# A change to a kernel

A Trainium2 kernel in raw Bass for eight cores. Each change is traced through the code before it is run; then its result is given, and at the end why.

## The inputs

From the reference program:

~~~python
kernel_name = 'mk_prb_d1_jaxref_2048_5a4065'
def setup_inputs(seed: int = 0):
    np.random.seed(seed)
    _w = jnp.asarray
    def _L0_attn_setup():
        import jax, jax.numpy as jnp
        import numpy as np
        NUM_HEADS = 16
        LN_EPS = 1e-05
        def _rope(x):
            S, D = (x.shape[-2], x.shape[-1])
            rot = D // 2
            inv_freq = 1.0 / 10000.0 ** (jnp.arange(0, rot, 2, dtype=jnp.float32) / rot)
            ang = jnp.arange(S, dtype=jnp.float32)[:, None] * inv_freq[None, :]
            ang = jnp.repeat(ang, 2, axis=-1)
            cos, sin = (jnp.cos(ang), jnp.sin(ang))
            xr, xp = (x[..., :rot], x[..., rot:])
            x1, x2 = (xr[..., 0::2], xr[..., 1::2])
            rot_half = jnp.stack((-x2, x1), axis=-1).reshape(xr.shape)
            xr = xr * cos + rot_half * sin
            return jnp.concatenate([xr, xp], axis=-1)
        key = jax.random.key(seed)
        k1, k2, k3 = jax.random.split(key, 3)
        B, S, D = (4, 2048, 2048)
        X = jax.random.normal(k1, (B, S, D), dtype=jnp.float32)
        ln_w = jnp.ones((D,), dtype=jnp.float32)
        ln_b = jnp.zeros((D,), dtype=jnp.float32)
        W_in = jax.random.normal(k2, (D, 3 * D), dtype=jnp.float32) * 0.02
        W_out = jax.random.normal(k3, (D, D), dtype=jnp.float32) * 0.02
        return {'X': X, 'ln_w': ln_w, 'ln_b': ln_b, 'W_in': W_in, 'W_out': W_out}
    _L0_attn_in = _L0_attn_setup()
    def _L0_ffn_setup():
        import jax, jax.numpy as jnp
        import numpy as np
        ZERO_POINT = 128.0
        def _dequant(wq, scale):
            return (wq.astype(jnp.float32) - ZERO_POINT) * scale[:, None]
        key = jax.random.key(seed)
        ks = jax.random.split(key, 7)
        H, I = (2048, 8192)
        B, S = (2, 2048)
        hidden_state = jax.random.normal(ks[0], (B, S, H), dtype=jnp.float32)
        gate_w = jax.random.randint(ks[1], (I, H), 0, 256, dtype=jnp.int32)
        up_w = jax.random.randint(ks[2], (I, H), 0, 256, dtype=jnp.int32)
        down_w = jax.random.randint(ks[3], (H, I), 0, 256, dtype=jnp.int32)
        gate_scale = jax.random.uniform(ks[4], (I,), dtype=jnp.float32) * 0.02
        up_scale = jax.random.uniform(ks[5], (I,), dtype=jnp.float32) * 0.02
        down_scale = jax.random.uniform(ks[6], (H,), dtype=jnp.float32) * 0.02
        return {'hidden_state': hidden_state, 'gate_w': gate_w, 'gate_scale': gate_scale, 'up_w': up_w, 'up_scale': up_scale, 'down_w': down_w, 'down_scale': down_scale}
    _L0_ffn_in = _L0_ffn_setup()
    _d = {
        "L0_attn_X": _L0_attn_in["X"],
        "L0_attn_ln_w": _L0_attn_in["ln_w"],
        "L0_attn_ln_b": _L0_attn_in["ln_b"],
        "L0_attn_W_in": _L0_attn_in["W_in"],
        "L0_attn_W_out": _L0_attn_in["W_out"],
        "L0_ffn_gate_w": _L0_ffn_in["gate_w"],
        "L0_ffn_gate_scale": _L0_ffn_in["gate_scale"],
        "L0_ffn_up_w": _L0_ffn_in["up_w"],
        "L0_ffn_up_scale": _L0_ffn_in["up_scale"],
        "L0_ffn_down_w": _L0_ffn_in["down_w"],
        "L0_ffn_down_scale": _L0_ffn_in["down_scale"],
    }
    _x0 = _d["L0_attn_X"]
    _d["L0_attn_X"] = jax.random.normal(jax.random.fold_in(jax.random.key(seed), 1), (4, 2048, 2048), dtype=_x0.dtype)
    del _x0
    return _d
~~~

## The kernel

This version passes the check below. Parts that the changes do not touch are left out, as marked.

~~~python
import math
from contextlib import ExitStack
import numpy as np
import ml_dtypes
import concourse.bass as bass
import concourse.mybir as mybir
from concourse.bass_utils import run_bass_kernel_spmd
F32 = mybir.dt.float32
BF16 = mybir.dt.bfloat16
AF = mybir.ActivationFunctionType
ALU = mybir.AluOpType
AX = mybir.AxisListType
BF = ml_dtypes.bfloat16
B, S, D, NH, DH, II = 4, 2048, 2048, 16, 128, 8192
ND = D // 128
NT = S // 128
NTO = 8
NI = II // 128
NJ = 64
SCALE = 1.0 / math.sqrt(DH)
EPS = 1e-5
# ... lines 22 to 34 left out
def plan_of(p):
# ... lines 36 to 40 left out
    total, done, steps = sum(w for w, _ in work), 0.0, [[] for _ in range(64)]
# ... lines 42 to 52 left out
for _i, _item in enumerate(_ORDER):
    FILL[2 + _i * 61 // len(_ORDER)].append(_item)
LATE = [8, 9, 10, 11, 0, 12, 1, 2, 13, 3, 4, 14, 5, 6, 15, 7] + list(range(16, 32))
WHOLE = [sum(_t >= 8 for _t in LATE[:_i + 1]) for _i in range(32)]
BEGUN = [_i + 1 - WHOLE[_i] for _i in range(32)]
PRODUCTS = [(1, 4), (3, 0), (0, 3), (4, 2), (2, 1), (5, 5), (6, 6)]
CASTS = [[[] for _ in range(64)] for _ in range(7)]
for _g in range(7):
    for _q in range(8):
        CASTS[_g][1 + 2 * _q].append(("w", 24 * (_g + 1) + 16 + _q))
        if _g < 6:
            CASTS[_g][17 + 2 * _q].append(("w", 24 * (_g + 2) + _q))
            CASTS[_g][41 + 2 * _q].append(("w", 24 * (_g + 2) + 8 + _q))
    for _q in range(10 if _g < 6 else 4):
        CASTS[_g][44 + 2 * _q].append(("o", 10 * _g + _q))
PARTS = [("w", _n) for _n in range(40)] + [_part for _steps in CASTS for _step in _steps for _part in _step]
RING = {_part: _i for _i, _part in enumerate(PARTS)}
# ... lines 70 to 75 left out
LAST = [3, 3, 3, 2]
BY_VECTOR = [(1, 3, 5, 7), (0, 1, 3, 5, 7, 9, 11, 13), (1, 4, 7, 10, 13), (1, 4, 7, 10, 13)]
# ... lines 78 to 84 stand in the diff
BLOCKS = [(2, 3), (0, 1, 3), (0, 2, 3), (0,)]
STEPS = 128
# ... lines 87 to 101 stand in the diff
    DONE += [(_t, 2 * _f + 1, 4 + _t) for _t in range(4)] + [(_t, 2 * _f, _t) for _t in range(4)]
# ... lines 103 to 110 stand in the diff
        d = {}
        def din(name, shape, dtype):
            d[name] = nc.dram_tensor(name, shape, dtype, kind="ExternalInput").ap()
        din("xb", [S, D], F32)
# ... lines 115 to 129 left out
        d["accs"] = nc.dram_tensor("accs", [NTO * 128, D], F32, kind="Internal").ap()
# ... lines 131 to 134 left out
        def at(name, shape, dtype, offset):
            return nc.alloc_sbuf_tensor_at(name, shape, dtype, offset=offset)
# ... lines 137 to 140 left out
        self.rstd = at("rstd_sb", [128, NT], F32, c + 2816)
        self.nmr = at("nmr_sb", [128, NT], F32, c + 2880)
        self.r1p = at("r1p", [128, NT], F32, c + 2944)
# ... lines 144 to 152 left out
        self.sqa = at("sqa", [128, NTO], F32, c + 5120)
        self.ln2 = at("ln2", [128, NTO], F32, c + 5248)
# ... lines 155 to 160 stand in the diff
        self.km = at("km", [128, 1], F32, c + 5664)
        self.biasc = [at(f"biasc{i}", [128, 2], F32, c + 5696 + 32 * i) for i in range(2)]
# ... lines 163 to 184 left out
        self.xt = [at(f"xt{t}", [128, D], F32, o) for t, o in enumerate(xt_at)]
        self.y = [at(f"y{i}", [128, D], BF16, o) for i, o in enumerate((124672, 202496, 218880, 222976))]
        self.ctxf = at("ctxf", [128, NH * 1024], BF16, a)
# ... lines 188 to 193 stand in the diff
        self.hres = [self.hall[0][:, i, :] for i in range(16)]
# ... lines 195 to 202 left out
        self.bc = [at(f"bc{i}", [128, 8, 512], BF16, 169728 + 8192 * k) for i, k in enumerate((0, 6, 2, 3, 4, 5, 1))]
        self.x1u = at("x1u", [128, 8, 512], BF16, 104192)
# ... lines 205 to 216 stand in the diff
        self.pj = b[0:2]
# ... lines 218 to 222 left out
        self.po = b[0:4]
        sem = lambda name: st.enter_context(nc.semaphore(name))
        self.s_const = [sem(f"s_const{i}") for i in range(5)]
        self.s_cs = [sem(f"s_cs{i}") for i in range(4)]
        self.s_vconst = sem("s_vconst")
# ... lines 228 to 246 left out
        self.s_ws = [sem(f"s_ws{i}") for i in range(2)]
# ... lines 248 to 257 left out
        self.s_ms = sem("s_ms")
# ... lines 259 to 269 left out
        self.s_poe = sem("s_poe")
        self.s_po = sem("s_po")
        self.s_pf = sem("s_pf")
        self.s_pp = sem("s_pp")
        self.s_poa = sem("s_poa")
# ... lines 275 to 280 stand in the diff
        self.s_pr = sem("s_pr")
        self.s_m = sem("s_m")
# ... lines 283 to 286 left out
        self.s_h = sem("s_h")
        self.s_hd = [sem(f"s_hd{i}") for i in range(2)]
        self.s_hb = [sem(f"s_hb{i}") for i in range(7)]
        self.s_ds = [sem(f"s_ds{i}") for i in range(2)]
# ... lines 291 to 305 stand in the diff
        self.nv = 0
# ... lines 307 to 309 left out
    def sync(self, e):
        d = self.d
        self.load_x(e, 0)
        for i, (name, dst) in enumerate([("lnwc", self.lnw), ("lnbc", self.lnb), ("idf", self.idf)]):
            e.dma_start(out=dst[:, :], in_=d[name][:, :]).then_inc(self.s_const[i], 16)
# ... lines 315 to 359 left out
        for i, (name, dst) in enumerate([("gscp", self.gsc), ("uscp", self.usc)]):
# ... lines 361 to 402 left out
        e.wait_ge(self.s_po, 16)
        self.load_wob(e, 3)
        for j in range(2, NJ):
# ... lines 406 to 408 left out
        for n in range(8):
            e.wait_ge(self.s_pr, NJ - 1 if n < 4 else NJ)
# ... lines 411 to 413 left out
        e.wait_ge(self.s_m, 7 * NJ)
        for i in range(2):
            self.load_h(e, i)
        e.wait_ge(self.s_h, 64)
# ... lines 418 to 427 stand in the diff
            self.load_raw(e, n)
        for i in range(12):
            e.wait_ge(self.s_st[i], 16 * (4 if 4 <= i < 8 else 2))
    def load_x(self, e, t):
        e.dma_start(out=self.xt[t][:, :], in_=self.d["xb"][t * 128:(t + 1) * 128, :]).then_inc(self.s_ldx[t], 16)
# ... lines 433 to 437 left out
    def load_part(self, e, part):
        i, (kind, n) = RING[part], part
        if i >= 4:
            before = PARTS[i - 4]
            if before[0] == "w":
                e.wait_ge(self.s_wc, before[1] + 1)
            else:
                self.store_part(e, before)
        src = (self.d["wip"][n // 8, :, n % 8 * 512:(n % 8 + 1) * 512] if kind == "w"
               else self.d["wop"][n // 16, :, n % 16 * 512:(n % 16 + 1) * 512])
        e.dma_start(out=self.wf32[i % 4][:, :], in_=src).then_inc(self.s_wl[i % 4], 16)
    def store_part(self, e, part):
        n = part[1]
        e.wait_ge(self.s_woc, n + 1)
        e.dma_start(out=self.d["wobs"][n // 16, :, n % 16 * 512:(n % 16 + 1) * 512], in_=self.wst[n % 2][:, :]
                    ).then_inc(self.s_ws[n % 2], 16)
    def load_turns(self, e, t):
        for name, dst in (("cosp", self.cos), ("sinp", self.sin)):
# ... lines 456 to 477 left out
    def load_wob(self, e, fg):
        for q in range(2):
            e.wait_ge(self.s_ws[q], 16 * 8 * (fg + 1))
        e.dma_start(out=self.wob[fg][:, :], in_=self.d["wobs"][fg, :, :]).then_inc(self.s_wob[fg], 16)
    def load_job(self, e, j):
        if j >= 2:
            e.wait_ge(self.s_pr, j - 1)
        src = self.d["ubp" if j % 2 else "gbp"][j // 2, :, :]
        e.dma_start(out=self.wr[j % 2][:, :], in_=src).then_inc(self.s_lw[j % 2], 16)
    def spill_h(self, e, p):
        if p < 30:
            e.wait_ge(self.s_h, 2 * p + 2)
            e.dma_start(out=self.d["hs"][p - 16, :, :], in_=self.hring[p % 2][:, :]).then_inc(self.s_hd[p % 2], 16)
    def load_h(self, e, i):
        e.dma_start(out=self.hback[i][:, :], in_=self.d["hs"][i, :, :]).then_inc(self.s_hb[i // 2], 16)
    def load_ds(self, e, q):
        e.dma_start(out=self.dsc[q % 2][:, :], in_=self.d["dsp"][q, :, :]).then_inc(self.s_ds[q % 2], 16)
# ... lines 495 to 501 stand in the diff
        self.first_tensor(e)
# ... lines 503 to 506 left out
    def first_tensor(self, e):
        e.wait_ge(self.s_const[2], 16)
        e.wait_ge(self.s_bs, 2)
        for _ in range(40):
# ... lines 511 to 590 left out
    def proj_tensor(self, e, p, i, c):
# ... lines 592 to 608 left out
        if c == ND - 1:
# ... lines 610 to 616 stand in the diff
        elif j >= 2:
# ... lines 618 to 622 left out
    def attn_tensor(self, e):
        for n in range(64 * 8):
# ... lines 625 to 633 left out
            e.matmul(self.psc[n % 2][:, :], self.k2[g % 2][:, hh * 2048 + kb * 128:hh * 2048 + (kb + 1) * 128],
                     self.q2[g % 2][:, hh * 1024 + qg * 512:hh * 1024 + qg * 512 + 512],
                     start=True, stop=True).then_inc(self.s_ms, 1)
# ... lines 637 to 690 left out
    def out_tensor(self, e):
# ... lines 692 to 703 left out
        for i in range(4, 32):
# ... lines 705 to 710 left out
            first = 14 if LATE[i] < 8 else 0
            for h in range(first, NH):
                self.outproj(e, i, h, first)
    def outproj(self, e, i, h, first):
        fg, tb = LATE[i] // NTO, LATE[i] % NTO
        m = e.matmul(self.po[i % 4][:, :], self.ctxf[:, h * 1024 + tb * 128:h * 1024 + (tb + 1) * 128],
                     self.wob[fg][:, h * 512:(h + 1) * 512], start=(h == first), stop=(h == NH - 1))
        if h == NH - 1:
            m.then_inc(self.s_po, 1)
    def gate_tensor(self, e):
        e.wait_ge(self.s_bc, 5)
        for j in range(NJ):
            e.wait_ge(self.s_pr, j + 1)
            for i, (w, b) in enumerate(PRODUCTS):
# ... lines 725 to 727 left out
                elif n < 4:
                    e.wait_ge(self.s_poe, WHOLE[28 + n])
                for c in range(8):
                    m = e.matmul(self.bank[n % 8][:, :], self.wc[j % 2][:, w * 1024 + c * 128:w * 1024 + (c + 1) * 128],
                                 self.bc[b][:, c, :], start=(c == 0), stop=(c == 7))
                m.then_inc(self.s_m, 1)
# ... lines 734 to 738 left out
            e.wait_ge(self.s_c, 6 * j + {1: 4, 3: 3, 4: 6}[i])
# ... lines 740 to 749 stand in the diff
                    e.wait_ge(self.s_hb[q], 32)
            for j, (first, _, rows) in enumerate(GROUPS[g]):
                for t in range(4):
# ... lines 753 to 761 stand in the diff
            if k < 15:
                m.then_inc(self.s_sp, 1)
    def rows_of(self, k, o, size):
        if k < 8:
            return self.hall[0][:, 2 * k:2 * k + 2, o:o + size]
        if k == 8:
            return self.hall[1][:, :, o:o + size]
        return self.hall[2][:, 2 * (k - 9):2 * (k - 9) + 2, o:o + size]
# ... lines 770 to 781 stand in the diff
            e.wait_ge(self.s_ed, 32 * f + 9 + t)
        else:
            e.wait_ge(self.s_ea, 12 * f + 9 + t)
    def left(self, e, i):
        if i % 16 == 15:
            e.wait_ge(self.s_pg, self.products(i // 16 + 1))
        else:
# ... lines 789 to 818 stand in the diff
        self.first_vector(e)
# ... lines 820 to 888 left out
    def turn_vector(self, e, p, r):
# ... lines 890 to 900 left out
        dst, size = (self.q2[p % 2], 1024) if kind[0] == "Q" else (self.k2[p % 2], 2048)
# ... lines 902 to 969 left out
    def scale_vector(self, e, u):
# ... lines 971 to 977 left out
        if g < 7:
            if g >= 2:
                e.wait_ge(self.s_cd[h % 2], 16 * (g - 1))
            dst, o = self.ctx[g % 2], h % 2 * 1024 + qg * 512
        else:
# ... lines 983 to 1003 stand in the diff
        for dst, one, two, op in ((2, x1t, x2u, ALU.add), (3, x1u, x2u, ALU.subtract), (4, x2t, x1t, ALU.subtract),
                                  (5, x1t, x1u, ALU.add), (6, x2t, x2u, ALU.add))[lo:hi]:
            e.tensor_tensor(self.bc[dst][:, :, :], one[:, :, :], two[:, :, :], op).then_inc(self.s_bc, 1)
    def prep_first(self, e, j):
        wr, wc = self.wr[j % 2], self.wc[j % 2]
        e.wait_ge(self.s_lw[j % 2], 16 * (j // 2 + 1))
        if j >= 2:
            e.wait_ge(self.s_m, 7 * (j - 1))
        self.vmark(e.tensor_scalar(wc[:, 0:2048], wr[:, 2048:4096], -128.0, None, ALU.add))
        self.vmark(e.tensor_scalar(wr[:, 0:2048], wr[:, 0:2048], -128.0, None, ALU.add))
        e.wait_ge(self.s_vself, self.nv)
        e.tensor_add(wc[:, 2048:4096], wr[:, 0:2048], wc[:, 0:2048])
    def prep_second(self, e, j):
        wr, wc = self.wr[j % 2], self.wc[j % 2]
        e.tensor_add(wc[:, 4096:5120], wc[:, 0:1024], wc[:, 1024:2048])
        e.tensor_tensor(wc[:, 5120:6144], wr[:, 1024:2048], wc[:, 0:1024], ALU.subtract)
        e.tensor_tensor(wc[:, 6144:7168], wr[:, 0:1024], wc[:, 1024:2048], ALU.subtract).then_inc(self.s_pr, 1)
    def gate_vector(self, e):
        for j in range(NJ):
            p = j // 2
            b, a, x = (self.bank[(7 * j + i) % 8] for i in (1, 3, 4))
            dst = self.su if j % 2 else self.sg[p % 2]
# ... lines 1026 to 1031 left out
            e.wait_ge(self.s_m, 7 * j + 2)
            if p >= 2 - j % 2:
                e.wait_ge(self.s_h, 2 * p if j % 2 else 2 * p - 2)
            e.tensor_add(c2t, b[:, :], self.sd[:, :]).then_inc(self.s_c, 1)
            if j + 1 < NJ:
                self.prep_second(e, j + 1)
            e.wait_ge(self.s_sn, 4 * j + 2)
            e.wait_ge(self.s_m, 7 * j + 4)
# ... lines 1040 to 1042 left out
            e.tensor_tensor(c2u, c2u, b[:, :], ALU.subtract).then_inc(self.s_c, 1)
            e.wait_ge(self.s_m, 7 * j + 5)
            e.tensor_add(c1u, x[:, :], self.scg[:, :]).then_inc(self.s_c, 1)
# ... lines 1046 to 1099 stand in the diff
                e.wait_ge(self.s_pg, base + t + 1)
                self.adds(e, at[4 + t], at[4 + t], b[t])
# ... lines 1102 to 1145 stand in the diff
    def scalar(self, e):
        self.first_scalar(e)
        self.attn_scalar(e)
        self.out_scalar(e)
# ... lines 1150 to 1156 stand in the diff
        e.wait_ge(self.s_const[0], 16)
        e.wait_ge(self.s_const[1], 16)
# ... lines 1159 to 1206 left out
    def scale_scalar(self, e, t):
        e.wait_ge(self.s_mv, ORD[t] + 1)
        self.amark(e.activation(self.lnv[:, t:t + 1], self.mv[:, t:t + 1, 1], AF.Ln, bias=self.eps2_c[:, :],
                                scale=1.0 + EPS))
        e.wait_ge(self.s_aself, self.na)
        e.activation(self.sc[:, t:t + 1], self.lnv[:, t:t + 1], AF.Exp, scale=-0.5).then_inc(self.s_sc, 1)
    def row_scalar(self, e, t, size):
# ... lines 1214 to 1217 left out
        e.activation(self.xt[t][:, 0:size], self.xt[t][:, 0:size], AF.Identity, bias=self.nm[:, t:t + 1],
                     scale=self.sc[:, t:t + 1]).then_inc(self.s_xha, 1)
# ... lines 1220 to 1225 left out
    def chunks_scalar(self, e, k, cs):
        for c in cs:
            n = 16 * k + c
            e.wait_ge(self.s_tr, n + 1)
            e.activation(self.xn2[k][:, c * 512:(c + 1) * 512], self.pst[n % 4][:, :], AF.Identity,
                         bias=self.lnb[:, c:c + 1], scale=self.lnw[:, c:c + 1]).then_inc(self.s_te, 1)
    def made_scalar(self, e, kind, t):
        self.evict_scalar(e, 0, PLACE[0][kind, t])
    def evict_scalar(self, e, p, i):
        kind, t = TILES[p][i]
        n = 28 * p + i
        src = self.pj[n % 2]
# ... lines 1238 to 1250 left out
        else:
            dst, size = (self.q2[p % 2], 1024) if kind[0] == "Q" else (self.k2[p % 2], 2048)
# ... lines 1253 to 1255 left out
            e.activation(dst[0:64, size + t * 512:size + t * 512 + 512], src[64:128, :], AF.Copy).then_inc(self.s_ev, 1)
    def attn_scalar(self, e):
        for n in range(64 * 8):
            g, s, u, kb = n // 64, n % 64, n // 16, n % 16
            hh = s // 32
            e.wait_ge(self.s_ms, n + 1)
# ... lines 1262 to 1267 left out
            e.activation(self.ebig[:, kb * 512:kb * 512 + 512], self.psc[n % 2][:, :], AF.Exp,
                         bias=self.biasc[g % 2][:, hh:hh + 1], scale=SCALE).then_inc(self.s_ex, 1)
# ... lines 1270 to 1273 left out
            else:
                for k, h in FILL[s]:
                    if h == 13:
# ... lines 1277 to 1296 stand in the diff
        e.wait_ge(self.s_ae, 16 * 8)
        for r in range(2):
            e.wait_ge(self.s_const[3 + r], 16)
        for j in range(NJ):
            d, c, f, g = (self.bank[(7 * j + i) % 8] for i in (0, 2, 5, 6))
            if j:
                self.finish_scalar(e, j - 1, 3)
            e.wait_ge(self.s_m, 7 * j + 1)
            if j:
                e.wait_ge(self.s_c, 6 * (j - 1) + 3)
            e.activation(self.sd[:, :], d[:, :], AF.Copy).then_inc(self.s_sn, 1)
            if j:
                self.finish_scalar(e, j - 1, 0)
            e.wait_ge(self.s_m, 7 * j + 3)
            if j:
                e.wait_ge(self.s_ad, 2 * j)
# ... lines 1313 to 1318 stand in the diff
            e.activation(self.sf[:, :], f[:, :], AF.Copy).then_inc(self.s_sn, 1)
            e.wait_ge(self.s_m, 7 * j + 7)
            e.activation(self.scg[:, :], g[:, :], AF.Copy).then_inc(self.s_sn, 1)
        self.finish_scalar(e, NJ - 1, 3)
        self.finish_scalar(e, NJ - 1, 0)
    def finish_scalar(self, e, j, t):
        p, up = j // 2, j % 2
        dst = (self.su if up else self.sg[p % 2])[:, t * 512:(t + 1) * 512]
# ... lines 1327 to 1329 left out
            e.wait_ge(self.s_ad, 2 * j + (2 if t == 0 else 1))
# ... lines 1331 to 1372 stand in the diff
        e.dma_start(out=self.d["out"][tb * 128:(tb + 1) * 128, q * 512:(q + 1) * 512], in_=self.sums[slot][:, :]
                    ).then_inc(self.s_st[slot], 16)
    def gpsimd(self, e):
# ... lines 1376 to 1419 left out
        for j in range(NJ):
            p = j // 2
            dst = self.su if j % 2 else self.sg[p % 2]
# ... lines 1423 to 1429 left out
            if j % 2 == 0:
                continue
# ... lines 1432 to 1434 left out
            for half in (1, 0):
                e.wait_ge(self.s_f, 4 * j + (3 if half else 4))
# ... lines 1437 to 1451 stand in the diff
    def cast_part(self, e, part):
        i, (kind, n) = RING[part], part
        e.wait_ge(self.s_wl[i % 4], 16 * (i // 4 + 1))
        if kind == "o":
            if n >= 2:
                e.wait_ge(self.s_ws[n % 2], 16 * (n // 2))
# ... lines 1458 to 1463 left out
    def row_pool(self, e, t, first):
        e.wait_ge(self.s_sc, ORD[t] + 1)
        e.wait_ge(self.s_ng, ORD[t] + 1)
        e.tensor_scalar(self.xt[t][:, first:], self.xt[t][:, first:], self.ngm[:, t:t + 1], self.sc[:, t:t + 1],
                        ALU.add, ALU.mult).then_inc(self.s_xhp, 1)
# ... lines 1469 to 1518 left out
        for w, base in enumerate((0, 2048, 4096)):
# ... lines 1520 to 1524 left out
    for fg in range(4):
# ... lines 1526 to 1573 left out
~~~

## The check

Each version is built for the chip and then run in the instruction-level simulator with its race detector on. The run must end, and the outputs must be finite and agree with the reference within bounds. A version can fail by a data race, a semaphore race, a deadlock, NaN or inf, wrong values, a read of memory that it has not written, or a refusal by the build. The simulator fills memory that was never written with NaN and refuses most reads of bytes that still belong to an earlier tile. The race detector takes semaphore waits and drains, with what follows from them, as order. Queue order serves between TensorE's matmuls and transposes, except in the row-tile case below; on another engine it does not order a compute instruction's write after an earlier compute instruction's read, whatever the distance. It also counts as data races, when nothing orders them, two engines on one PSUM bank and 32-partition quadrant, reads included; two matmuls from different row tiles of one tiling mode into one bank and quadrant; and two Pool instructions in which different Q7 cores both read or both write the same 16 partitions, the cores being counted from each operand's start partition. A wait on an engine's compute instruction covers its earlier compute instructions. Most reads of SBUF or PSUM bytes last written under another tensor's name are refused, padding included.

## Change 1, to the kernel above

~~~diff
--- before.py
+++ after.py
@@ -78,7 +78,7 @@
 BY_REST = [tuple(_c for _c in range(16) if _c not in _cs) for _cs in BY_VECTOR]
 OUT = [(_n % 16 in BY_VECTOR[_n // 16], sum((_i % 16 in BY_VECTOR[_i // 16]) == (_n % 16 in BY_VECTOR[_n // 16])
                                             for _i in range(_n + 1))) for _n in range(64)]
-GROUPS = [[(0, (2, 3), (1024, 1536, "-")), (4, (3,), (0, 1024, "+"))],
+GROUPS = [[(0, (3,), (0, 1024, "+")), (4, (2, 3), (1024, 1536, "-"))],
           [(0, (1, 3), (0,)), (4, (0, 1), (0, 512, "-"))],
           [(4, (2, 0), (1536,)), (0, (0, 3), (0, 1536, "+"))],
           [(4, (0,), (512, 1536, "+"))]]
@@ -87,15 +87,12 @@
 PAIRS = list(range(16)) + [30, 31] + list(range(16, 30))
 RAW = [(_i, _b) for _i in range(STEPS) for _b in BLOCKS[_i // 16 % 4]]
 RAWS = {_x: _n for _n, _x in enumerate(RAW)}
-MADE = []
+SUMS, BY_DVE, BY_ACT = [], [], []
 for _i in range(STEPS):
-    _g, _row = _i // 16 % 4, []
-    for _j, _x in enumerate(GROUPS[_g]):
-        if len(_x[2]) == 3:
-            _by_vector = _i < 2 or (_g == 0 and _j == 1) or (_g == 3 and _i % 2 == 0)
-            _row.append((_j, "v" if _by_vector else "p"))
-    MADE.append(_row)
-COUNT = {_e: [sum(_x[1] == _e for _row in MADE[:_i + 1] for _x in _row) for _i in range(STEPS)] for _e in "vp"}
+    _group = GROUPS[_i // 16 % 4]
+    SUMS.append((SUMS[-1] if _i else 0) + sum(len(_x[2]) == 3 for _x in _group))
+    BY_DVE.append((BY_DVE[-1] if _i else 0) + any(len(_x[1]) == 2 for _x in _group))
+    BY_ACT.append((BY_ACT[-1] if _i else 0) + any(len(_x[1]) == 1 for _x in _group))
 DONE = []
 DONE_STEP = []
 for _f in range(2):
@@ -103,8 +100,8 @@
     for _t in range(4):
         DONE += [(4 + _t, 2 * _f, 4 + _t), (4 + _t, 2 * _f + 1, 8 + _t)]
     DONE_STEP += [64 * _f + _k for _k in (36, 39, 42, 45)]
-    DONE_STEP += ([64 + _k for _k in (3, 4, 5, 6, 7, 7, 8, 8, 9, 9, 10, 10)] if _f == 0 else
-                  [64 + _k for _k in (53, 55, 57, 59)] + [128] * 8)
+    DONE_STEP += [64 + _k for _k in ((-12, -10, -8, -6, 4, 5, 6, 8, 9, 10, 12, 13) if _f == 0 else
+                                     (52, 53, 54, 55, 56, 57, 58, 59, 60, 61, 62, 63))]
 class Program:
     def __init__(self, nc, st):
         self.nc = nc
@@ -155,6 +152,7 @@
         self.ngm = at("ngm", [128, NT], F32, c + 5312)
         self.eps2_c = at("eps2_c", [128, 1], F32, c + 5376)
         self.sc = at("sc", [128, NT], F32, c + 5440)
+        self.zero_point = at("zero_point", [128, 1], F32, c + 5408)
         self.nm = at("nm", [128, NT], F32, c + 5504)
         self.mx = at("mx", [128, 6], F32, c + 5568)
         self.qm = at("qm", [128, 1], F32, c + 5632)
@@ -188,6 +186,7 @@
         self.early = [at(f"early{i}", [128, 512], F32, a + 32768 + 2048 * i) for i in range(8)]
         wob_at = [145152, a + 49152, 87808, 145152]
         self.wob = [at(f"wob{i}", [128, 8192], BF16, o) for i, o in enumerate(wob_at)]
+        self.xr = [at(f"xr{i}", [128, 512], F32, o) for i, o in enumerate((112384, 114432, 227072))]
         self.xst = [at(f"xst{i}", [128, 512], F32, (161536, 136960)[i // 4] + 2048 * (i % 4)) for i in range(8)]
         self.hall = [at("hall0", [128, 16, 2048], BF16, a), at("hall1", [128, 2, 2048], BF16, 161536),
                      at("hall2", [128, 14, 2048], BF16, 169728)]
@@ -205,12 +204,13 @@
         self.x2t = at("x2t", [128, 8, 512], BF16, 128768)
         self.hback = [self.hall[2][:, i, :] for i in range(14)]
         self.raw = [at(f"raw{i}", [128, 1024], BF16, 116480 + 2048 * i) for i in range(8)]
-        self.wd = [[at(f"wd{i}{j}", [128, 1024], BF16, 87808 + 4096 * i + 2048 * j) for j in range(2)] for i in range(2)]
+        self.wd = [[at(f"wd{i}{j}", [128, 1024], BF16, o + 2048 * j) for j in range(2)]
+                   for i, o in enumerate((87808, 91904, 102144))]
         self.hd = [[at(f"hd{i}{j}", [128, 2, 512], BF16, o) for j, o in enumerate(os)]
-                   for i, os in enumerate(((96000, 98048), (100096, 157440)))]
-        self.xl = [at(f"xl{i}", [128, 512], F32, 102144 + 2048 * i) for i in range(3)]
-        self.accl = [at(f"accl{i}", [128, 512], F32, 108288 + 2048 * i) for i in range(3)]
-        self.dsc = [at(f"dsc{i}", [128, 512], F32, o) for i, o in enumerate((114432, 159488))]
+                   for i, os in enumerate(((96000, 98048), (100096, 157440), (106240, 108288)))]
+        self.xl = [at(f"xl{i}", [128, 512], F32, 110336 + 2048 * i) for i in range(3)]
+        self.dsc = [at(f"dsc{i}", [128, 512], F32, o) for i, o in enumerate((227072, 159488))]
+        self.tail = [at(f"tail{i}", [128, 512], F32, o) for i, o in enumerate((89856, 98048))]
         self.sums = [at(f"sums{i}", [128, 512], F32, 132864 + 2048 * i) for i in range(12)]
         self.bank = [nc.alloc_psum_tensor(f"bank{i}", [128, 512], F32) for i in range(8)]
         b = self.bank
@@ -275,6 +275,9 @@
         self.s_r1p = sem("s_r1p")
         self.s_as = [sem(f"s_as{i}") for i in range(8)]
         self.s_ae = sem("s_ae")
+        self.s_xr = [sem(f"s_xr{i}") for i in range(3)]
+        self.s_xn = sem("s_xn")
+        self.s_pob = sem("s_pob")
         self.s_xl = sem("s_xl")
         self.s_bc = sem("s_bc")
         self.s_lw = [sem(f"s_lw{i}") for i in range(2)]
@@ -291,15 +294,14 @@
         self.s_lr = [sem(f"s_lr{i}") for i in range(8)]
         self.s_wd = sem("s_wd")
         self.s_hv = sem("s_hv")
-        self.s_hp = sem("s_hp")
+        self.s_wa = sem("s_wa")
+        self.s_pm = sem("s_pm")
+        self.s_pu = sem("s_pu")
         self.s_sp = sem("s_sp")
         self.s_pg = sem("s_pg")
         self.s_ed = sem("s_ed")
         self.s_ea = sem("s_ea")
         self.s_lx = [sem(f"s_lx{i}") for i in range(3)]
-        self.s_la = [sem(f"s_la{i}") for i in range(3)]
-        self.s_rx = sem("s_rx")
-        self.s_ra = sem("s_ra")
         self.s_fm = sem("s_fm")
         self.s_fn = sem("s_fn")
         self.s_st = [sem(f"s_st{i}") for i in range(12)]
@@ -418,10 +420,10 @@
         for q in range(2):
             self.load_ds(e, q)
         for n in range(8, len(RAW)):
-            if n % 2 == 0 and n // 2 - 3 < 7:
-                for i in (2 * (n // 2 - 3), 2 * (n // 2 - 3) + 1):
+            if n < 14:
+                for i in (2 * (n - 7), 2 * (n - 7) + 1):
                     self.load_h(e, i)
-            if RAW[n] == (75, 2):
+            if RAW[n] == (84, 0):
                 e.wait_ge(self.s_fn, 16)
                 for q in (2, 3):
                     self.load_ds(e, q)
@@ -495,7 +497,9 @@
     def load_raw(self, e, n):
         i, b = RAW[n]
         if n >= 8:
-            e.wait_ge(self.s_wd, RAW[n - 8][0] + 1)
+            before = RAW[n - 8][0]
+            e.wait_ge(self.s_wd, BY_DVE[before])
+            e.wait_ge(self.s_wa, BY_ACT[before])
         e.dma_start(out=self.raw[n % 8][:, :], in_=self.d["dwp"][64 * (i // 64) + 16 * b + i % 16, :, :]
                     ).then_inc(self.s_lr[n % 8], 16)
     def tensor(self, e):
@@ -610,7 +614,7 @@
             m.then_inc(self.s_pj, 1)
     def norm_tensor(self, e, p, j):
         if p == 0 and j == 0:
-            e.wait_ge(self.s_vconst, 5)
+            e.wait_ge(self.s_vconst, 6)
         e.wait_ge(self.s_jn, 6 * p + j + 1)
         if p:
             e.wait_ge(self.s_nr, 6 * p + j)
@@ -740,10 +744,9 @@
     def down_tensor(self, e):
         for i in range(STEPS):
             f, g, k = i // 64, i // 16 % 4, i % 16
-            e.wait_ge(self.s_wd, i + 1)
-            e.wait_ge(self.s_hv, COUNT["v"][i])
-            if COUNT["p"][i]:
-                e.wait_ge(self.s_hp, COUNT["p"][i])
+            e.wait_ge(self.s_wa, BY_ACT[i])
+            e.wait_ge(self.s_wd, BY_DVE[i])
+            e.wait_ge(self.s_hv, SUMS[i])
             if i == 16:
                 e.wait_ge(self.s_h, 64)
                 for q in range(7):
@@ -753,9 +756,9 @@
                     if k == 0:
                         self.free_tensor(e, f, g, j, t)
                     for o in range(2):
-                        src = (self.hd[i % 2][j][:, o, t * 128:(t + 1) * 128] if len(rows) == 3
+                        src = (self.hd[i % 3][j][:, o, t * 128:(t + 1) * 128] if len(rows) == 3
                                else self.rows_of(k, rows[0] + t * 128, 128)[:, o, :])
-                        m = e.matmul(self.bank[first + t][:, :], src, self.wd[i % 2][j][:, o * 512:(o + 1) * 512],
+                        m = e.matmul(self.bank[first + t][:, :], src, self.wd[i % 3][j][:, o * 512:(o + 1) * 512],
                                      start=(k == 0 and o == 0), stop=(k == 15 and o == 1))
                     if k == 15:
                         m.then_inc(self.s_pg, 1)
@@ -770,12 +773,14 @@
     def free_tensor(self, e, f, g, j, t):
         if g == 0 and f == 0:
             self.taken_tensor(e, 7 * NJ - 8 + (t if j == 0 else 4 + t))
+        elif g == 0 and j == 0:
+            e.wait_ge(self.s_ed, 18 + 2 * t)
         elif g == 0:
-            e.wait_ge(self.s_ed, 18 + 2 * t if j == 0 else 26 + 2 * t)
+            e.wait_ge(self.s_ed, 26 + 2 * t)
         elif g == 1 and j == 0:
+            e.wait_ge(self.s_ea, 12 * f + t + 1)
+        elif g == 1:
             e.wait_ge(self.s_ed, 32 * f + t + 1)
-        elif g == 1:
-            e.wait_ge(self.s_ea, 12 * f + t + 1)
         elif g == 2 and j == 0:
             e.wait_ge(self.s_ea, 12 * f + 5 + t)
         elif g == 2:
@@ -789,30 +794,21 @@
             e.wait_ge(self.s_sp, i + 1 - i // 16)
     def products(self, n):
         return 28 * (n // 4) + 8 * (n % 4)
-    def sum_rows(self, e, i, engine):
-        k = i % 16
-        for j, by in MADE[i]:
-            if by != engine:
-                continue
-            if i < 2:
-                e.wait_ge(self.s_m, 7 * (NJ - 1))
-            else:
-                self.left(e, i - 2)
-            if i < 16 and k == 8:
-                e.wait_ge(self.s_h, 64)
-            if i < 16 and k > 8:
-                e.wait_ge(self.s_hb[k - 9], 32)
-            one, two, op = GROUPS[i // 16 % 4][j][2]
-            e.tensor_tensor(self.hd[i % 2][j][:, :, :], self.rows_of(k, one, 512), self.rows_of(k, two, 512),
-                            ALU.add if op == "+" else ALU.subtract).then_inc(self.s_hv if engine == "v" else self.s_hp, 1)
+    def room(self, e, i):
+        if i < 2:
+            e.wait_ge(self.s_m, 7 * (NJ - 1))
+        elif i == 2:
+            e.wait_ge(self.s_m, 7 * NJ)
+        else:
+            self.left(e, i - 3)
     def vmark(self, inst):
         inst.then_inc(self.s_vself, 1)
         self.nv += 1
     def vector(self, e):
         for dst, val in ((self.halves, 0.0), (self.ones_f, 1.0), (self.eps_c, EPS),
-                         (self.eps2_c, EPS * EPS)):
+                         (self.eps2_c, EPS * EPS), (self.zero_point, -128.0)):
             e.memset(dst[:, :], val).then_inc(self.s_vconst, 1)
-        e.wait_ge(self.s_vconst, 4)
+        e.wait_ge(self.s_vconst, 5)
         for h in (0, 64):
             m = e.memset(self.halves[h:h + 64, h:h + 64], 1.0)
         m.then_inc(self.s_vconst, 1)
@@ -983,21 +979,31 @@
             dst, o = self.ctxf, h * 1024 + qg * 512
         e.tensor_mul(dst[:, o:o + 512], self.pcx[u % 2][:, :], self.rb[:, :]).then_inc(self.s_cx, 1)
     def out_vector(self, e):
+        self.vmark(e.tensor_scalar(self.r1p[:, 0:NTO], self.rstd[:, 0:NTO], 1.0, None, ALU.add))
+        e.tensor_mul(self.nmr[:, 0:NTO], self.ngm[:, 0:NTO], self.rstd[:, 0:NTO]).then_inc(self.s_r1p, 1)
         self.rows_of_products(e, 0, 2)
         done = 2
-        for i in range(16):
+        for i in range(32):
             k = LATE[i]
+            e.wait_ge(self.s_po, i + 1)
             if k < 8:
-                e.wait_ge(self.s_po, i + 1)
                 e.tensor_add(self.early[k][:, :], self.po[i % 4][:, :], self.early[k][:, :]).then_inc(self.s_poa, 1)
-                if k in (0, 2, 4):
-                    self.rows_of_products(e, done, done + 1)
-                    done += 1
-        e.tensor_scalar(self.r1p[:, 0:NTO], self.rstd[:, 0:NTO], 1.0, None, ALU.add)
-        e.tensor_mul(self.nmr[:, 0:NTO], self.ngm[:, 0:NTO], self.rstd[:, 0:NTO]).then_inc(self.s_r1p, 1)
-        e.wait_ge(self.s_po, 24)
-        self.prep_first(e, 0)
-        self.prep_second(e, 0)
+                e.wait_ge(self.s_xn, i + 1)
+                e.wait_ge(self.s_poa, BEGUN[i])
+                e.tensor_add(self.early[k][:, :], self.early[k][:, :], self.xr[i % 3][:, :]).then_inc(self.s_pob, 1)
+            else:
+                n = WHOLE[i] - 1
+                if n >= 8:
+                    e.wait_ge(self.s_as[n % 8], 16 * (n // 8))
+                e.wait_ge(self.s_xn, i + 1)
+                e.tensor_add(self.xst[n % 8][:, :], self.po[i % 4][:, :], self.xr[i % 3][:, :]).then_inc(self.s_poe, 1)
+            if k in (0, 2, 4):
+                self.rows_of_products(e, done, done + 1)
+                done += 1
+            if i == 25:
+                self.prep_first(e, 0)
+            if i == 27:
+                self.prep_second(e, 0)
     def rows_of_products(self, e, lo, hi):
         e.wait_ge(self.s_xl, 64)
         x1t, x2u, x1u, x2t = self.bc[0], self.bc[1], self.x1u, self.x2t
@@ -1046,54 +1052,57 @@
             e.wait_ge(self.s_c, 6 * j + 3)
             e.tensor_tensor(c1t, c1t, x[:, :], ALU.subtract).then_inc(self.s_c, 1)
     def weights_vector(self, e, i):
-        if i < 2:
-            e.wait_ge(self.s_m, 7 * (NJ - 1))
-        else:
-            self.left(e, i - 2)
-        group = GROUPS[i // 16 % 4]
+        k, group = i % 16, GROUPS[i // 16 % 4]
+        self.room(e, i)
         for j, (_, parts, _) in enumerate(group):
-            for b in parts:
-                n = RAWS[i, b]
-                e.wait_ge(self.s_lr[n % 8], 16 * (n // 8 + 1))
-            raw, dst = [self.raw[RAWS[i, b] % 8] for b in parts], self.wd[i % 2][j]
-            if len(parts) == 1:
-                m = e.tensor_scalar(dst[:, :], raw[0][:, :], -128.0, None, ALU.add)
-            else:
-                m = e.tensor_tensor(dst[:, :], raw[0][:, :], raw[1][:, :], ALU.subtract)
-        m.then_inc(self.s_wd, 1)
-        self.sum_rows(e, i, "v")
+            if len(parts) == 2:
+                for b in parts:
+                    n = RAWS[i, b]
+                    e.wait_ge(self.s_lr[n % 8], 16 * (n // 8 + 1))
+                one, two = (self.raw[RAWS[i, b] % 8] for b in parts)
+                m = e.tensor_tensor(self.wd[i % 3][j][:, :], one[:, :], two[:, :], ALU.subtract)
+        if i // 16 % 4 < 3:
+            m.then_inc(self.s_wd, 1)
+        if i < 16 and k == 8:
+            e.wait_ge(self.s_h, 64)
+        if i < 16 and k > 8:
+            e.wait_ge(self.s_hb[k - 9], 32)
+        for j, (_, _, rows) in enumerate(group):
+            if len(rows) == 3:
+                one, two, op = rows
+                e.tensor_tensor(self.hd[i % 3][j][:, :, :], self.rows_of(k, one, 512), self.rows_of(k, two, 512),
+                                ALU.add if op == "+" else ALU.subtract).then_inc(self.s_hv, 1)
     def down_vector(self, e):
-        e.wait_ge(self.s_h, 64)
         n = 0
-        for i in range(1, STEPS + 1):
-            g = i // 16 - 1
-            if i % 16 == 1 and i > 16:
-                self.add_first(e, g)
-            if i < STEPS:
-                self.weights_vector(e, i)
-            if i % 16 == 1 and i > 16:
-                self.add_rest(e, g)
-            while n < 32 and DONE_STEP[n] == i < STEPS:
-                self.finish_vector(e, n)
+        for i in range(1, STEPS):
+            border = i % 16 == 2 and i > 16
+            if border:
+                self.add_first(e, i // 16 - 1)
+            self.weights_vector(e, i)
+            if border:
+                self.add_rest(e, i // 16 - 1)
+            while n < 32 and DONE_STEP[n] == i:
+                if n < 24:
+                    self.finish_vector(e, n)
+                else:
+                    self.before_vector(e, n)
                 n += 1
-        self.add_first(e, 7)
-        while n < 32:
-            if n == 28:
-                self.add_rest(e, 7)
-            self.finish_vector(e, n)
-            n += 1
+        for n in range(24, 32):
+            self.last_vector(e, n)
     def adds(self, e, dst, one, two, op=ALU.add):
         e.tensor_tensor(dst[:, :], one[:, :], two[:, :], op).then_inc(self.s_ed, 1)
     def add_first(self, e, n):
         f, g = n // 4, n % 4
         at, b, base = self.sums, self.bank, self.products(n)
+        if n == 0:
+            e.wait_ge(self.s_h, 64)
         if g == 0:
             for t in range(4):
                 if f:
                     e.wait_ge(self.s_st[t], 16)
                 e.wait_ge(self.s_ea, 12 * f + t + 1)
-                e.wait_ge(self.s_pg, base + t + 1)
-                self.adds(e, at[t], at[4 + t], b[t])
+                e.wait_ge(self.s_pg, base + 4 + t + 1)
+                self.adds(e, at[t], at[4 + t], b[4 + t])
         elif g == 1:
             for t in range(4):
                 e.wait_ge(self.s_ea, 12 * f + t + 1)
@@ -1102,44 +1111,67 @@
             for t in range(4):
                 e.wait_ge(self.s_ea, 12 * f + 5 + t)
                 self.adds(e, at[8 + t], at[8 + t], b[t])
-        elif g == 2:
+        elif g == 3:
+            for t in range(4):
+                e.wait_ge(self.s_pg, base + t + 1)
+                e.wait_ge(self.s_ed, 32 * f + 13 + t)
+                self.adds(e, at[4 + t], at[4 + t], b[4 + t])
+                e.wait_ge(self.s_ed, 32 * f + 18 + 2 * t)
+                self.adds(e, at[8 + t], at[8 + t], b[4 + t])
+    def add_rest(self, e, n):
+        f, g = n // 4, n % 4
+        at, b, base = self.sums, self.bank, self.products(n)
+        if g == 2:
             for t in range(4):
                 e.wait_ge(self.s_ed, 32 * f + t + 1)
                 e.wait_ge(self.s_ea, 12 * f + 9 + t)
                 self.adds(e, at[t], at[t], at[4 + t])
-        else:
-            for t in range(2):
-                self.add_last(e, f, t, base)
-    def add_rest(self, e, n):
-        f, g = n // 4, n % 4
-        at, b, base = self.sums, self.bank, self.products(n)
-        if g == 2:
             for t in range(4):
                 e.wait_ge(self.s_pg, base + 4 + t + 1)
                 e.wait_ge(self.s_ed, 32 * f + 13 + t)
                 self.adds(e, at[t], at[t], b[t])
                 e.wait_ge(self.s_ed, 32 * f + 9 + t)
                 self.adds(e, at[8 + t], at[8 + t], b[t], ALU.subtract)
-        elif g == 3:
-            for t in range(2, 4):
-                self.add_last(e, f, t, base)
-    def add_last(self, e, f, t, base):
-        at, b = self.sums, self.bank
-        e.wait_ge(self.s_pg, base + t + 1)
-        e.wait_ge(self.s_ea, 12 * f + 9 + t)
-        self.adds(e, at[4 + t], at[4 + t], b[4 + t])
-        e.wait_ge(self.s_ed, 32 * f + 18 + 2 * t)
-        self.adds(e, at[8 + t], at[8 + t], b[4 + t])
+    def summed(self, e, n):
+        f, o, slot = n // 16, n % 16, DONE[n][2]
+        t = slot % 4
+        if o < 4:
+            e.wait_ge(self.s_ed, 32 * f + 5 + t)
+        elif o < 8:
+            e.wait_ge(self.s_ed, 32 * f + 17 + 2 * t)
+        elif f == 0:
+            e.wait_ge(self.s_ed, 25 + 2 * t if slot < 8 else 26 + 2 * t)
+        else:
+            e.wait_ge(self.s_ed, 32 + (13 + t if slot < 8 else 18 + 2 * t))
     def finish_vector(self, e, n):
         _, q, slot = DONE[n]
-        f, o, t = n // 16, n % 16, slot % 4
         dst = self.sums[slot]
-        e.wait_ge(self.s_ds[q % 2], 16 * (f + 1))
-        e.wait_ge(self.s_ed, 32 * f + (5 + t if o < 4 else 17 + 2 * t if o < 8 else 25 + 2 * t if slot < 8 else 26 + 2 * t))
+        e.wait_ge(self.s_ds[q % 2], 16 * (n // 16 + 1))
+        self.summed(e, n)
         e.tensor_mul(dst[:, :], dst[:, :], self.dsc[q % 2][:, :]).then_inc(self.s_fm, 1)
-        e.wait_ge(self.s_ra, n + 1)
+        e.wait_ge(self.s_lx[n % 3], 16 * (n // 3 + 1))
         e.wait_ge(self.s_fm, n + 1)
         e.tensor_add(dst[:, :], dst[:, :], self.xl[n % 3][:, :]).then_inc(self.s_fn, 1)
+    def before_vector(self, e, n):
+        _, q, slot = DONE[n]
+        dst = self.sums[slot]
+        e.wait_ge(self.s_ds[q % 2], 16 * 2)
+        self.summed(e, n)
+        e.tensor_mul(dst[:, :], dst[:, :], self.dsc[q % 2][:, :]).then_inc(self.s_pm, 1)
+        e.wait_ge(self.s_lx[n % 3], 16 * (n // 3 + 1))
+        e.wait_ge(self.s_pm, n - 23)
+        e.tensor_add(dst[:, :], dst[:, :], self.xl[n % 3][:, :]).then_inc(self.s_pu, 1)
+    def last_vector(self, e, n):
+        _, q, slot = DONE[n]
+        dst = self.sums[slot]
+        tmp = self.tail[n % 2]
+        e.wait_ge(self.s_pg, self.products(7) + slot % 4 + 1)
+        if n >= 26:
+            e.wait_ge(self.s_fn, n - 1)
+        e.tensor_mul(tmp[:, :], self.bank[4 + slot % 4][:, :], self.dsc[q % 2][:, :]).then_inc(self.s_fm, 1)
+        e.wait_ge(self.s_pu, n - 23)
+        e.wait_ge(self.s_fm, n + 1)
+        e.tensor_add(dst[:, :], dst[:, :], tmp[:, :]).then_inc(self.s_fn, 1)
     def amark(self, inst):
         inst.then_inc(self.s_aself, 1)
         self.na += 1
@@ -1150,7 +1182,7 @@
         self.gate_scalar(e)
         self.down_scalar(e)
     def first_scalar(self, e):
-        e.wait_ge(self.s_vconst, 4)
+        e.wait_ge(self.s_vconst, 5)
         for t in range(4):
             self.scale_scalar(e, t)
             self.row_scalar(e, t, 2048 if t < 3 else 1024)
@@ -1277,20 +1309,37 @@
                         e.wait_ge(self.s_pf, k + 1)
                         e.activation(self.early[k][:, :], self.po[k % 2][:, :], AF.Copy).then_inc(self.s_pp, 1)
     def out_scalar(self, e):
+        e.wait_ge(self.s_r1p, 1)
+        e.wait_ge(self.s_ms, 512)
+        for q in range(2):
+            e.wait_ge(self.s_ws[q], 16 * 32)
+        for i in range(3):
+            self.load_xr(e, i)
+        for i in range(2):
+            self.xr_scalar(e, i)
         for i in range(32):
             t, fg = LATE[i] % NTO, LATE[i] // NTO
             dst = self.d["accs"][t * 128:(t + 1) * 128, fg * 512:(fg + 1) * 512]
+            if i + 2 < 32:
+                self.xr_scalar(e, i + 2)
             if fg == 0:
-                e.wait_ge(self.s_poa, BEGUN[i])
+                e.wait_ge(self.s_pob, BEGUN[i])
                 e.dma_start(out=dst, in_=self.early[t][:, :]).then_inc(self.s_ae, 16)
             else:
                 n = WHOLE[i] - 1
-                e.wait_ge(self.s_po, i + 1)
-                if n >= 8:
-                    e.wait_ge(self.s_as[n % 8], 16 * (n // 8))
-                e.activation(self.xst[n % 8][:, :], self.po[i % 4][:, :], AF.Copy).then_inc(self.s_poe, 1)
                 e.wait_ge(self.s_poe, n + 1)
                 e.dma_start(out=dst, in_=self.xst[n % 8][:, :]).then_inc(self.s_as[n % 8], 16)
+            if i + 3 < 32:
+                self.load_xr(e, i + 3)
+    def load_xr(self, e, i):
+        t, fg = LATE[i] % NTO, LATE[i] // NTO
+        e.dma_start(out=self.xr[i % 3][:, :], in_=self.d["xb"][t * 128:(t + 1) * 128, fg * 512:(fg + 1) * 512]
+                    ).then_inc(self.s_xr[i % 3], 16)
+    def xr_scalar(self, e, i):
+        t = LATE[i] % NTO
+        e.wait_ge(self.s_xr[i % 3], 16 * (i // 3 + 1))
+        e.activation(self.xr[i % 3][:, :], self.xr[i % 3][:, :], AF.Identity, bias=self.nmr[:, t:t + 1],
+                     scale=self.r1p[:, t:t + 1]).then_inc(self.s_xn, 1)
     def gate_scalar(self, e):
         for r in range(8):
             e.wait_ge(self.s_as[r], 16 * 3)
@@ -1313,6 +1362,9 @@
             e.activation(self.scg[:, :], c[:, :], AF.Copy).then_inc(self.s_sn, 1)
             self.finish_scalar(e, j, 2)
             self.finish_scalar(e, j, 1)
+            if j == NJ - 1:
+                self.weights_scalar(e, 0)
+                self.weights_scalar(e, 1)
             e.wait_ge(self.s_m, 7 * j + 6)
             if j:
                 e.wait_ge(self.s_ad, 2 * j - 1)
@@ -1331,42 +1383,49 @@
         scale = (self.usc if up else self.gsc)[:, 2 * p + t // 2:2 * p + t // 2 + 1]
         e.activation(dst, dst, AF.Identity if up else AF.Silu, scale=scale).then_inc(self.s_f, 1)
     def down_scalar(self, e):
-        e.wait_ge(self.s_h, 64)
         e.wait_ge(self.s_m, 7 * NJ)
-        e.wait_ge(self.s_r1p, 1)
         for n in range(3):
             self.load_rest(e, n)
-        for n in range(2):
-            self.rest_scalar(e, n)
-        for n in range(32):
-            f, o = n // 16, n % 16
-            if o == 0:
-                self.copy_scalar(e, f, 0)
-                self.copy_scalar(e, f, 1)
-            if o == 4:
-                self.copy_scalar(e, f, 2)
+        n = 0
+        for i in range(2, STEPS):
+            if i % 16 == 2 and i > 16:
+                self.copy_scalar(e, i // 64, i // 16 % 4 - 1)
+            self.weights_scalar(e, i)
+            while n < 24 and DONE_STEP[n] + 2 <= i:
+                self.store_out(e, n)
+                self.load_rest(e, n + 3)
+                n += 1
+        for n in range(27, 32):
+            self.load_rest(e, n)
+        for n in range(24, 32):
             self.store_out(e, n)
-            if n + 3 < 32:
-                self.load_rest(e, n + 3)
-            if n + 2 < 32:
-                self.rest_scalar(e, n + 2)
+    def weights_scalar(self, e, i):
+        for j, (_, parts, _) in enumerate(GROUPS[i // 16 % 4]):
+            if len(parts) == 1:
+                n = RAWS[i, parts[0]]
+                self.room(e, i)
+                e.wait_ge(self.s_lr[n % 8], 16 * (n // 8 + 1))
+                e.activation(self.wd[i % 3][j][:, :], self.raw[n % 8][:, :], AF.Identity, bias=self.zero_point[:, :]
+                             ).then_inc(self.s_wa, 1)
     def copy_scalar(self, e, f, g):
+        if g not in (0, 1, 2):
+            return
+        if f == 0 and g == 0:
+            e.wait_ge(self.s_h, 64)
         for t in range(4):
             slot, before = (4 + t, 2 * f) if g == 0 else (8 + t, f) if g == 1 else (4 + t, 2 * f + 1)
             if before:
                 e.wait_ge(self.s_st[slot], 16 * before)
-            e.wait_ge(self.s_pg, self.products(4 * f + g) + (0 if g == 2 else 4) + t + 1)
-            e.activation(self.sums[slot][:, :], self.bank[4 + t][:, :], AF.Copy).then_inc(self.s_ea, 1)
-    def rest_scalar(self, e, n):
-        tb = DONE[n][0]
-        e.wait_ge(self.s_lx[n % 3], 16 * (n // 3 + 1))
-        e.activation(self.xl[n % 3][:, :], self.xl[n % 3][:, :], AF.Identity, bias=self.nmr[:, tb:tb + 1],
-                     scale=self.r1p[:, tb:tb + 1]).then_inc(self.s_rx, 1)
+            e.wait_ge(self.s_pg, self.products(4 * f + g) + (4 if g == 1 else 0) + t + 1)
+            e.activation(self.sums[slot][:, :], self.bank[(0 if g == 0 else 4) + t][:, :], AF.Copy).then_inc(self.s_ea, 1)
     def load_rest(self, e, n):
         tb, q, _ = DONE[n]
-        for name, dst, sem in (("xb", self.xl, self.s_lx), ("accs", self.accl, self.s_la)):
-            e.dma_start(out=dst[n % 3][:, :], in_=self.d[name][tb * 128:(tb + 1) * 128, q * 512:(q + 1) * 512]
-                        ).then_inc(sem[n % 3], 16)
+        if n >= 27:
+            e.wait_ge(self.s_pu, n - 26)
+        elif n >= 3:
+            e.wait_ge(self.s_fn, n - 2)
+        e.dma_start(out=self.xl[n % 3][:, :], in_=self.d["accs"][tb * 128:(tb + 1) * 128, q * 512:(q + 1) * 512]
+                    ).then_inc(self.s_lx[n % 3], 16)
     def store_out(self, e, n):
         tb, q, slot = DONE[n]
         e.wait_ge(self.s_fn, n + 1)
@@ -1437,15 +1496,6 @@
                 o = half * 1024
                 e.tensor_mul(h[:, o:o + 1024], self.sg[p % 2][:, o:o + 1024], self.su[:, o:o + 1024]
                              ).then_inc(self.s_h, 1)
-        n = 0
-        for i in range(STEPS + 1):
-            if i < STEPS:
-                self.sum_rows(e, i, "p")
-            while n < 32 and (DONE_STEP[n] <= i + 3 and n < 26 or i == STEPS):
-                e.wait_ge(self.s_rx, n + 1)
-                e.wait_ge(self.s_la[n % 3], 16 * (n // 3 + 1))
-                e.tensor_add(self.xl[n % 3][:, :], self.xl[n % 3][:, :], self.accl[n % 3][:, :]).then_inc(self.s_ra, 1)
-                n += 1
     def cast_pool(self, e, j):
         for q in range(8):
             self.cast_part(e, ("w", 8 * j + q))
~~~

### Trace

1. The diff in order.
   - GROUPS[0] swaps its two products between banks 0-3 and 4-7.
   - MADE/COUNT give way to SUMS, BY_DVE, BY_ACT. DONE_STEP is renumbered.
   - New tiles: zero_point, xr (112384, 114432, 227072), wd and hd in three slots, xl moved, accl gone, dsc0 at 227072, tail.
   - New semaphores: s_xr, s_xn, s_pob, s_wa, s_pm, s_pu. Gone: s_hp, s_la, s_rx, s_ra.
   - Sync: load_h order, dsc reload point, load_raw waits.
   - Tensor: s_vconst 6, s_wa/s_wd/s_hv waits, modulo 3, free_tensor.
   - Vector: fifth memset, xb residual added in out_vector, no Pool row sums, the last group finished from PSUM.
   - Scalar: xr loads and affine, part-3 or part-0 weight conversion, loads of xl from accs only.
   - Pool: its down loop is removed.

2. Constants. zero_point is 4 bytes at c+5408, between eps2_c (c+5376) and sc (c+5440). Vector waits s_vconst 5 before the halves memsets add the sixth; first_scalar waits 5, norm_tensor 6. Every count has one set of increments behind it.

3. Does the GROUPS[0] swap reach every reader? copy_scalar for g == 0 reads bank[0+t] at s_pg base+t+1 into sums[4+t]. add_first reads b[4+t] at base+4+t+1. free_tensor for g=1 waits s_ea for banks 0-3 and s_ed for banks 4-7. For f=1, g=0, banks 0-3 wait s_ed 18+2t, which is the second reader in add_rest of group 2, and banks 4-7 wait 26+2t. The swap is consistent.

4. s_ed numbering. Group 0 gives 1..4, group 1 gives 5..12, group 2 gives 13..16 and then 17+2t/18+2t, group 3 gives 25+2t/26+2t. In f=1 the borders are i=18,34,...,114, so n=0..6 and the total is 32+24=56. summed() asks at most 32+18+6=56. It is reachable.

5. xr. The slot for i=3 is reloaded after scalar has waited s_pob BEGUN[0] or s_poe WHOLE[0], which is the vector add that read it. xr[0] and xr[1] run from 112384 to 116480. If wc[1] lies there (its address is left out), prep_first(1)'s wait on s_vself covers the i=31 add before wc[2048:] is written. The wc and wr addresses are not printed, so nothing rests on this.

6. r1p and nmr now come before the output loop. r1p goes through vmark and nmr increments s_r1p; a wait on nmr covers the earlier r1p. out_scalar waits s_r1p 1 before xr_scalar. Closed.

7. hd[1][1] at 157440 was first written after down_vector's wait for s_h 64. That wait is gone, and room(1) asks only s_m 441. Which gate buffer held 157440 is in lines left out, so this stays undecided.

8. Three-slot ring: room(i) for i>=3 is left(i-3), the tensor step that read wd[i%3] and hd[i%3]. At i=2 it is s_m 448. Slot reuse is covered.

9. finish_vector and loads, f=0. DONE_STEP is 36,39,42,45,52,54,56,58,68,... Scalar stores n once DONE_STEP[n]+2 <= i, then calls load_rest(n+3), which waits s_fn n+1. At n=0: vector needs xl[0] (loaded before the loop) at step 36; scalar stores at i=38. Vector's n=3 (step 45) needs the load issued after scalar i=38. This flows. The dsc reload before RAW (84, 0) waits s_fn 16, met at step 77. It flows too.

10. The end of f=1. DONE_STEP for n=16..19 is 100,103,106,109, and for n=20..31 it is 116..127. So vector runs before_vector(n=24) at i=120, n=25 at 121, n=26 at 122, n=27 at 123. Who loads xl for each? Inside scalar's loop the condition is `n < 24`, so the largest load is `self.load_rest(e, 23 + 3)` = 26, at i=121 (119+2). Loads 27..31 stand in `for n in range(27, 32)`, after `for i in range(2, STEPS)`.

11. Does vector at step 123 need load 27? before_vector waits `self.s_lx[n % 3], 16 * (n // 3 + 1)` = s_lx[0] >= 160. Loads into xl[0] are n=0,3,...,24, nine of them, giving 144. The tenth is n=27. Vector stops here, with weights_vector(123) issued and weights_vector(124) not.

12. Can scalar leave its loop meanwhile? GROUPS[3] has parts (0,), so weights_scalar runs room(i) each step. i=126 needs left(123). That is s_sp >= 124-7 = 117, and tensor step 123 has its hd from vector, so it passes. i=127 needs left(124): s_sp >= 125-7 = 118, which is tensor step 124 (k=12 < 15, one increment).

13. Tensor step 124 waits `self.s_hv, SUMS[124]`. GROUPS[3] has rows (512, 1536, "+"), length 3, so SUMS[124] = SUMS[123]+1. That increment comes only from weights_vector(124), behind the blocked before_vector(27). Pool no longer makes any row sums. The cycle is vector (s_lx[0] 160) -> scalar (s_sp 118 at i=127) -> tensor (s_hv SUMS[124]) -> vector.

14. Could another engine issue load 27? load_rest is called in the printed code only in down_scalar, and s_lx is incremented only in load_rest. In the passing code no such tie existed: the last eight finishes stood at step 128, after all the weights. The cycle does not depend on timing.

15. The last part, for completeness: tail[0] is wd[0][1] and tail[1] is hd[0][1], unused in group 3. s_fm and s_pu counts match. It is never reached.

16. Ranking. The cycle of steps 10-13 is certain on every schedule. The hd[1][1] question in step 7 would come earlier in time but cannot be shown from the printed lines. The forecast is a deadlock near down step 124, with vector waiting for the load of xl for n=27.

Verdict before the run: it deadlocks (chance of passing: 3 in 100).

### Result

The version deadlocked.

~~~text
DeadlockException: Deadlock detected!
simulate(): machine quiescent with 5 timeline(s) still parked — deadlock:
  Core 0: ACT waits for PE, PE waits for DVE, DVE waits for ACT.
  Core 0: ACT is stuck at I-24368 (EventSemaphore, just before kernel.py:1408): s_sp (Sem233) is 117 and must be >= 118. PE I-15568 (Matmult, kernel.py:761) would add 1, but comes 8 instructions after I-15560, where PE is stuck; 2 more instructions would add to it.
  Core 0: PE is stuck at I-15560 (EventSemaphore, just before kernel.py:761): s_hv (Sem229) is 156 and must be >= 157. DVE I-19885 (TensorTensor, kernel.py:1073) would add 1, but comes 4 instructions after I-19881, where DVE is stuck; 3 more instructions would add to it.
  Core 0: DVE is stuck at I-19881 (EventSemaphore, just before kernel.py:1163): s_lx0 (Sem237) is 144 and must be >= 160. ACT I-24372 (DMACopy, kernel.py:1427) would add 16, but comes 4 instructions after I-24368, where ACT is stuck; 1 more instruction would add to it.
  Core 0: SP is stuck at I-1951 (EventSemaphore): s_st4 (Sem246) is 48 and must be >= 64. ACT I-24382 (DMACopy, kernel.py:1432) would add 16, but comes 14 instructions after I-24368, where ACT is stuck.
  Core 0: PL is stuck at I-25735 (EventSemaphore, just after kernel.py:1497): barrier_Pool_Activation_PE_DVE_SP_gather (Sem96) is 0 and must be >= 4. ACT I-25726 (Drain, just after kernel.py:1432) would add 1, but comes 30 instructions after I-24368, where ACT is stuck; 3 more instructions would add to it.
~~~

## Trying a fix

Steps 10 to 13 found this cycle: DVE holds at `s_lx0` 144 of 160, ACT at `s_sp` 117 of 118, PE at `s_hv` 156 of 157. A repair must issue loads 27 to 31 inside the scalar loop, keeping their `s_pu` waits.

~~~diff
--- before.py
+++ after.py
@@ -1396,6 +1396,7 @@
                 self.load_rest(e, n + 3)
                 n += 1
-        for n in range(27, 32):
-            self.load_rest(e, n)
+            while 24 <= n < 29 and DONE_STEP[n] + 2 <= i:
+                self.load_rest(e, n + 3)
+                n += 1
         for n in range(24, 32):
             self.store_out(e, n)
~~~

Loads 27 to 31 now go out at scalar steps 122 to 126, one step before vector's steps 123 to 127 need them. Each waits for a `before_vector` two steps back, while `room` reaches back three tensor steps, so no cycle remains. Each `xl` slot still waits for its reader, and the counts are unchanged. The untested risk is `last_vector`, its PSUM reads and the final values; the tail's waits look consistent. Chance of passing: 84 in 100.

The patched version passed the check.

The run confirms that the cycle is gone and that the `last_vector` and PSUM path, which the forecast called the untested risk, passes the check; the patched version was not run on a chip. The patch cures the fault and undoes nothing of the change. ACT gives up a little freedom: it now waits on `s_pu` between conversions. Sync could issue these five loads instead, after its `load_raw` loop and before the `s_st` waits, so a repair need not put them inside the scalar loop, as the text before the patch says it must; that variant was not run.

## Why change 1 failed

The rule comes from the code: each engine runs its stream in order, and a wait is met only by an increment that stands behind no wait depending on it. The debugging page of the Trainium skill lists unsatisfiable waits as a cause of hangs, so a chip would hang too (not run). In the kernel before the change the last eight finishes came after all vector weights, and ACT converted no weights.

The trace in hindsight. The deciding steps are 10 to 13, and the message bears them out. One wording in step 4 is wrong: the borders i=18, 34, ..., 114 and n=0..6 span both halves, and those of f=1 are i=82, 98 and 114 (n=4..6); its total of 56 stands. Step 7 left hd[1][1] at 157440 open because of left-out lines. The patched version has the same printed lines there and passed, so the check finds no race there. Step 5 is likewise conditional, since the wc addresses are not printed.

To carry over. When loads sit on an engine that now also feeds a ring of weights, check that no wait ahead of a load on that engine depends on the load's consumer, also for loads that stand behind the loop; count the last trips, where the consumer's block holds back the ring itself.
